# A change to a kernel

A Trainium2 kernel in raw Bass. Each change is traced through the code before it is run; then its result is given, and at the end why.

## The inputs

From the reference program:

~~~python
kernel_name = 'mk_xattn_seq_d4_seqx_r4_f4b385'
~~~

The reference program's inputs, by name, type and shape:

~~~text
x: float32 [8, 112, 256]
ctx_768: float32 [8, 375, 192]
mask_BxS_bf0: bool [8, 112]
mask_BxS2_bf0: bool [8, 375]
L0_xattn_Wq1: float32 [256, 1024]
L0_xattn_Wk1: float32 [256, 1024]
L0_xattn_Wv1: float32 [256, 1024]
L0_xattn_Wo1: float32 [1024, 256]
L0_xattn_bo1: float32 [256]
L0_xattn_Wq2: float32 [256, 1024]
L0_xattn_Wk2: float32 [192, 1024]
L0_xattn_Wv2: float32 [192, 1024]
L0_xattn_Wo2: float32 [1024, 256]
L0_xattn_bo2: float32 [256]
L0_xattn_Wp: float32 [256, 2048]
L0_xattn_bp: float32 [2048]
L0_xattn_Wf: float32 [1024, 256]
L0_xattn_bf: float32 [256]
L0_xattn_g1: float32 [256]
L0_xattn_b1: float32 [256]
L0_xattn_g2: float32 [256]
L0_xattn_b2: float32 [256]
L0_xattn_g3: float32 [256]
L0_xattn_b3: float32 [256]
L1_xattn_wq1: float32 [256, 1024]
L1_xattn_wk1: float32 [256, 1024]
L1_xattn_wv1: float32 [256, 1024]
L1_xattn_wo1: float32 [1024, 256]
L1_xattn_bo1: float32 [256]
L1_xattn_wq2: float32 [256, 1024]
L1_xattn_wk2: float32 [192, 1024]
L1_xattn_wv2: float32 [192, 1024]
L1_xattn_wo2: float32 [1024, 256]
L1_xattn_bo2: float32 [256]
L1_xattn_w_ff1: float32 [256, 2048]
L1_xattn_b_ff1: float32 [2048]
L1_xattn_w_ff2: float32 [1024, 256]
L1_xattn_b_ff2: float32 [256]
L1_xattn_ln1_g: float32 [256]
L1_xattn_ln1_b: float32 [256]
L1_xattn_ln2_g: float32 [256]
L1_xattn_ln2_b: float32 [256]
L1_xattn_ln3_g: float32 [256]
L1_xattn_ln3_b: float32 [256]
L2_xattn_Wq: float32 [256, 1024]
L2_xattn_Wk: float32 [192, 1024]
L2_xattn_Wv: float32 [192, 1024]
L2_xattn_Wo: float32 [1024, 256]
L2_xattn_bo: float32 [256]
L2_xattn_gamma: float32 [256]
L2_xattn_beta: float32 [256]
L3_xattn_ln1_w: float32 [256]
L3_xattn_ln1_b: float32 [256]
L3_xattn_qkv_w: float32 [256, 768]
L3_xattn_qkv_b: float32 [768]
L3_xattn_proj_w: float32 [256, 256]
L3_xattn_proj_b: float32 [256]
L3_xattn_ln2_w: float32 [256]
L3_xattn_ln2_b: float32 [256]
L3_xattn_q_w: float32 [256, 256]
L3_xattn_q_b: float32 [256]
L3_xattn_k_w: float32 [192, 256]
L3_xattn_k_b: float32 [256]
L3_xattn_v_w: float32 [192, 256]
L3_xattn_v_b: float32 [256]
L3_xattn_out_w: float32 [256, 256]
L3_xattn_out_b: float32 [256]
L3_xattn_ln3_w: float32 [256]
L3_xattn_ln3_b: float32 [256]
L3_xattn_mlp1_w: float32 [256, 1024]
L3_xattn_mlp1_b: float32 [1024]
L3_xattn_mlp2_w: float32 [1024, 256]
L3_xattn_mlp2_b: float32 [256]
~~~

## The kernel

This version passes the check below. Parts that the changes do not touch are left out, as marked.

~~~python
from collections import namedtuple
from contextlib import ExitStack
import numpy as np
import concourse.bass as bass
from concourse import mybir
B, T, C = 8, 112, 256
S2, E = 375, 192
SP = S2 + 1
KM = S2 // 3
H = 16
PAIR = 2 * T
NPAIR = B // 2
CHUNK = 4 * T
EPS = 1e-5
MASKED = -1e38
LAG_T, LAG_A = 2, 3
WO_AFTER, LNH_AFTER, LNT_AFTER = 1.1, 2.5, 3.1
NP_, WQ = 4, 512
Stage = namedtuple("Stage", "i self_ small ln res q k v o items loop_items end_items qscale escale nscale")
def make_stages():
    W = 1024
    L0s = dict(i=0, self_=True, small=False, ln=0, res=0, q=(0, 0, W), k=(1, 0, W), v=(2, 0, W), o=(3, 0, C),
# ... lines 23 to 36 left out
FF = namedtuple("FF", "value gate out ln res bias act early late")
FFS = {
    1: FF(2, 3, 0, 2, 2, 0, "erf", ((11, 4), (12, 5), (13, 1)), (14, 2)),
    3: FF(1, 2, 4, 5, 5, 16, "tanh", ((22, 0), (23, 3), (24, 5)), (25, 1)),
    6: FF(None, 5, 1, 9, 9, 32, "erf", (), None),
}
FIRST_ITEMS = ((0, 0), (1, 1), (2, 2), (3, 3))
N_LN = 10
Ev = namedtuple("Ev", "kind st a b par batch n seg prev", defaults=(None,) * 7)
def affine(c0, c1=0):
    return (c0, c1)
def at(c, p, plus=0):
    return c[0] + plus + c[1] * p if c[1] else c[0] + plus
DONE_KINDS = {"q": "q_lo", "k": "k_lo", "v": "v_ready", "wo": "x_ready", "ff2": "x_ready", "lnt": "hT_ready",
              "ffg": "gelu_ready", "ffa": "hid_ready"}
class Shape:
    def __init__(self, st):
        self.G = 4 if st.self_ else 1
        self.NU = H // self.G
        self.HPT = 4 if st.small else 2
        self.NT = H // self.HPT
        self.M = 32 if st.small else 64
        self.keys = T if st.self_ else S2
        self.KT = 1 if st.self_ else 3
        self.krows = T if st.self_ else KM
        self.VH = H * self.M // 512
        self.NV = self.VH * self.KT
        self.NO = 1 if st.small else 2
def build_schedule():
    stages = make_stages()
    shapes = [Shape(s) for s in stages]
    base = {"u": [0], "k": [0], "q": [0], "v": [0], "a": [0], "m": [0]}
    for s, sh in zip(stages, shapes):
# ... lines 70 to 74 left out
        base["m"].append(base["m"][-1] + (B if s.small else 0))
    def kv_pieces(st, tb, tp, with_k, with_q):
        sh = shapes[st.i]
        qs = [Ev("q", st, a=t, batch=tp) for t in range(sh.NT)] if with_q else []
        ks = [Ev("k", st, a=t, batch=tp if st.self_ else tb) for t in range(sh.NT)] if with_k else []
        vs = [Ev("v", st, a=hf, b=m, batch=tb) for hf in range(sh.VH) for m in range(sh.KT)]
        return qs, ks, vs
    def pair_events(st, last):
        sh = shapes[st.i]
        out = []
        def put(time, kind, **kw):
            out.append((time, Ev(kind, st, **kw)))
        for par in range(2):
            t0 = par * sh.NU
            me, nxt, nxt_pair = affine(par, 2), affine(par + 1, 2), affine(1, 1)
            for u in range(sh.NU):
                put(t0 + u, "scores", a=u, par=par, batch=me)
                put(t0 + u + 1, "norm", a=u, par=par, batch=me)
                put(t0 + u + LAG_T + .4, "trans", a=u, par=par, batch=me)
                put(t0 + u + LAG_A + .8, "av", a=u, par=par, batch=me)
                per = sh.NU // sh.NO
                if u % per == per - 1:
                    put(t0 + u + LAG_A + .85, "ao", a=u // per, par=par, batch=me)
            end = t0 + sh.NU - 1 + LAG_A
            put(end + 1 + WO_AFTER, "wo", a=st.res, b=st.res < N_LN - 1, par=par, batch=me)
            put(end + 1 + LNH_AFTER, "lnh", a=st.res + 1, par=par, batch=me)
            put(end + 1 + LNT_AFTER, "lnt", a=st.res + 1, par=par, batch=me)
            if st.i == 0:
                put(t0 + 1.5, "ctx", par=par, batch=me)
            if not (last and par == 1):
                put(t0 + (LAG_A - 2 if st.self_ else LAG_A + 3), "src", par=par, batch=nxt)
                if st.small:
                    put(t0 + sh.NU / 2, "mask", par=par + 1, batch=nxt)
                if st.self_:
                    for hf in range(sh.VH):
                        put(t0 + LAG_A + .2 + .4 * hf, "v", a=hf, b=0, par=par, batch=nxt)
                else:
                    for t in range(sh.NT):
                        ready = (t + 1) * sh.HPT - 1 + .2
                        at_ = max(ready, LAG_A + 4.2 + t) if sh.NT == 8 else ready
                        put(t0 + at_, "k", a=t, par=par, batch=nxt)
                    for m in range(sh.KT):
                        if st.small:
                            put(t0 + 8.6 + 2 * m, "v", a=0, b=m, par=par, batch=nxt)
                        else:
                            put(t0 + LAG_A + 9.6 + 1.5 * m, "v", a=0, b=m, par=par, batch=nxt)
                            put(end + .9 + m, "v", a=1, b=m, par=par, batch=nxt)
            if par == 1 and not last:
                for t in range(sh.NT):
                    if not st.self_:
                        put(t0 + (t + 1) * sh.HPT - 1 + .6, "q", a=t, par=par, batch=nxt_pair)
                    else:
                        step = 1 if st.small else .75
                        put(t0 + .2 + step * t, "q", a=t, par=par, batch=nxt_pair)
                        put(t0 + .55 + step * t, "k", a=t, par=par, batch=nxt_pair)
        for n, (i, slot) in enumerate(st.loop_items):
            put(sh.NU / 4 + n * sh.NU / 2, "w", a=i, b=slot, par=0, batch=affine(0, 1))
        if last:
            n = len(st.end_items) * 4
            for m, (i, slot) in enumerate((i, c) for i in st.end_items for c in range(4)):
                put(LAG_A + 1 + m * (2 * sh.NU - LAG_A - 2) / n, "w", a=i[0], b=i[1], par=0, batch=affine(slot))
        return out
    segments = []
    def prologue(st):
        qs, ks, vs = kv_pieces(st, affine(0), affine(0), True, True)
        zero = [Ev("zero", st, batch=affine(0))] if st.small and st.self_ else []
        mask = [Ev("mask", st, par=0, batch=affine(0))] if st.small else []
        return zero + mask + [e for pair in zip(qs, ks) for e in pair] + vs
    def in_turn(events, t0=0.0, step=1.0):
        return [(t0 + step * i, e) for i, e in enumerate(events)]
    segs = []
    first = [Ev("w", stages[0], a=i, b=s, batch=affine(c)) for i, s in FIRST_ITEMS[:2] for c in range(4)]
    for b in range(B):
        first.append(Ev("ln0", stages[0], a=0, par=b % 2, batch=affine(b)))
        first.append(Ev("lnh", stages[0], a=0, par=b % 2, batch=affine(b)))
        first.append(Ev("lnt", stages[0], a=0, par=b % 2, batch=affine(b)))
        if b == 1:
            first += [Ev("w", stages[0], a=i, b=s, batch=affine(c)) for i, s in FIRST_ITEMS[2:] for c in range(4)]
    first.append(Ev("src", stages[0], batch=affine(0)))
    first += prologue(stages[0])
    segs.append((0, 1, in_turn(first)))
    for st in stages:
        L = 2 * shapes[st.i].NU
        normal = pair_events(st, False)
        now = [(t, e) for t, e in normal if t < L]
        left = [(t - L, e._replace(par=e.par - 2, batch=(e.batch[0] - e.batch[1], e.batch[1]))) for t, e in normal if t >= L]
        segs.append((0, 1, now))
        segs.append((1, 3, now + left))
        final = pair_events(st, True) + left
        direct = st.i not in FFS and st.i + 1 < len(stages)
        follow = prologue(stages[st.i + 1]) if direct and st.self_ else []
        if follow:
            final += [(L - .5, Ev("src", follow[0].st, batch=affine(0)))]
            kv = [e for e in follow if e.kind != "v"]
            final += in_turn(kv, L + .2, .4) + in_turn([e for e in follow if e.kind == "v"], L + LAG_A + 2.2, .4)
        segs.append((3, 4, final))
        ev = []
        if st.res + 2 < N_LN:
            ev.append(Ev("bo", st, a=st.res + 2, par=0, batch=affine(0)))
        if st.i in FFS:
            ff = FFS[st.i]
            for c in range(2):
                for t in range(8):
                    ev.append(Ev("ffg", st, a=t, b=c))
                    if ff.value is not None:
                        ev.append(Ev("ffa", st, a=t, b=c))
                    if c == 0 and ff.early and t < 6:
                        ev += [Ev("w", st, a=i, b=s, batch=affine(q))
                               for i, s in ff.early[t // 2:t // 2 + 1] for q in (2 * (t % 2), 2 * (t % 2) + 1)]
                for j in range(4):
                    b = 4 * c + j
                    ev.append(Ev("ff2", st, a=ff.res, b=j, par=b % 2, batch=affine(b)))
                    if ff.res < N_LN - 1 and j:
                        ev.append(Ev("lnh", st, a=ff.res + 1, par=(b - 1) % 2, batch=affine(b - 1)))
                        ev.append(Ev("lnt", st, a=ff.res + 1, par=(b - 1) % 2, batch=affine(b - 1)))
                if ff.res < N_LN - 1:
                    ev.append(Ev("lnh", st, a=ff.res + 1, par=1, batch=affine(4 * c + 3)))
                    ev.append(Ev("lnt", st, a=ff.res + 1, par=1, batch=affine(4 * c + 3)))
            if ff.res + 2 < N_LN:
                ev.append(Ev("bo", st, a=ff.res + 2, par=0, batch=affine(0)))
            if ff.late:
                ev += [Ev("w", st, a=ff.late[0], b=ff.late[1], batch=affine(q)) for q in range(4)]
        if st.i + 1 < len(stages) and not follow:
            ev.append(Ev("src", stages[st.i + 1], batch=affine(0)))
            ev += prologue(stages[st.i + 1])
        if ev:
            segs.append((3, 4, in_turn(ev)))
    def made_by(e):
        sh = shapes[e.st.i]
        b0, b1 = e.batch or (0, 0)
        if e.kind in ("q", "k"):
            n = affine(base[e.kind][e.st.i] + sh.NT * b0 + e.a + 1, sh.NT * b1)
        elif e.kind == "v":
            n = affine(base["v"][e.st.i] + sh.NV * b0 + e.a * sh.KT + e.b + 1, sh.NV * b1)
        elif e.kind in ("wo", "ff2", "lnt"):
            n = affine(8 * e.a + b0 + 1, b1)
        else:
            n = affine(16 * sorted(FFS).index(e.st.i) + 8 * e.b + e.a + 1)
        return DONE_KINDS[e.kind], n
# ... lines 214 to 226 left out
        before = {k: affine(made[k] - made_here[k] * p0 * looped, made_here[k] * looped) for k in made}
# ... lines 228 to 265 left out
ITEM_OF = {
# ... lines 267 to 270 left out
FF_ITEMS = {1: (8, 9, 10), 3: (19, 20, 21), 6: (None, 30, 31)}
def program(nc, x_in, ctxT, wts, lnp, bo, bff, bsm, mask_s, mask_x, out):
    F32, F32R, I32, U8 = mybir.dt.float32, mybir.dt.float32r, mybir.dt.int32, mybir.dt.uint8
    ACT, ALU, AX = mybir.ActivationFunctionType, mybir.AluOpType, mybir.AxisListType
    stages, shapes, base, segments, item_done = build_schedule()
    with ExitStack() as ctx:
        def sb(name, shape, dt=F32):
            return ctx.enter_context(nc.sbuf_tensor(name, shape, dt))
        def sem(name):
            return ctx.enter_context(nc.semaphore(name))
        x = sb("x", [T, B, C])
        hT_hi, hT_lo = sb("hT_hi", [128, 2, B * T], F32R), sb("hT_lo", [128, 2, B * T], F32R)
        W = sb("W", [128, 6, 2, 2048], F32R)
        wraw = sb("wraw", [128, 2, WQ])
        KS = sb("KS", [128, H, SP], F32R)
        V = sb("V", [128, 3, 1024])
        QH, QL = sb("QH", [128, H, PAIR], F32R), sb("QL", [128, H, PAIR], F32R)
        AOT_hi, AOT_lo = sb("AOT_hi", [128, 8, T], F32R), sb("AOT_lo", [128, 8, T], F32R)
        P = sb("P", [128, NP_, CHUNK])
        PT = sb("PT", [128, 2, CHUNK])
        src = sb("src", [128, 3 * SP], F32R)
# ... lines 292 to 303 left out
        bn6, mv = sb("bn6", [T, 6]), sb("mv", [T, 2, 2])
        ve, rstd, mhalf = sb("ve", [T, 2]), sb("rstd", [T, 2]), sb("mhalf", [T, 1])
        ctx_split = nc.dram_tensor("ctx_split", [B, 128, 3 * SP], F32).ap()
        def bank(name):
            return ctx.enter_context(nc.psum_tensor(name, [128, 512], F32))
        pS = [bank("pS0"), bank("pS1")]
        pT = [bank("pT0"), bank("pT1")]
        pO = [bank("pO0"), bank("pO1")]
        pG = [bank("pG0"), bank("pG1")]
        consts_in = sem("consts_in")
        x_in_sem = sem("x_in_sem")
        bo_in = sem("bo_in")
        craw_in = sem("craw_in")
        ctx_out = sem("ctx_out")
        src_in = sem("src_in")
        mask_in = [sem("mask_in0"), sem("mask_in1")]
        wraw_in = [sem("wraw_in0"), sem("wraw_in1")]
        out_done = sem("out_done")
        const_ready = sem("const_ready")
        ident0 = sem("ident0")
        w_hi, w_lo = sem("w_hi"), sem("w_lo")
# ... lines 325 to 327 left out
        scored = sem("scored")
# ... lines 329 to 337 left out
        q_zero = sem("q_zero")
# ... lines 339 to 344 left out
        ln_stats, ln_mv = sem("ln_stats"), sem("ln_mv")
        ln_ve, ln_rstd = sem("ln_ve"), sem("ln_rstd")
        ln_h = sem("ln_h")
        hT_hi_ready, ln_full, hT_ready = sem("hT_hi_ready"), sem("ln_full"), sem("hT_ready")
        mask_f, mask_ready = sem("mask_f"), sem("mask_ready")
        block = ctx.enter_context(nc.Block())
        def unit(e, p, u=None):
            sh = shapes[e.st.i]
            u = e.a if u is None else u
            return at(affine(base["u"][e.st.i] + e.par * sh.NU + u, 2 * sh.NU), p)
        def unit_ring(e, u=None):
            return (e.a if u is None else u) % 4
        def of_batch(e, p, per):
            return at(affine(per * e.batch[0], per * e.batch[1]), p)
        def k_tiles_before(e, p):
            sh = shapes[e.st.i]
            step = sh.NT if e.st.self_ else 2 * sh.NT
            off = 0 if e.st.self_ else e.par * sh.NT
            return at(affine(base["k"][e.st.i] + off, step), p)
        def wait(eng, s, n):
            if type(n) is int and n <= 0:
                return
            eng.wait_ge(s, n)
        def wait_apart(eng, s, n):
            if type(n) is not int:
                n = eng.to_reg(n)
            elif n <= 0:
                return
            eng.wait_ge(const_ready, 1)
            eng.wait_ge(s, n)
        def side(e):
            return e.par % 2
        def v_column(e, parity):
            return 512 * parity if e.st.small and not e.st.self_ else 0
        def bank_of(e):
            return e.n[0] % 2
        def walk(eng, emit, delays={}):
            for p0, p1, timed in segments:
                events = [e for _, e in sorted(timed, key=lambda x: x[0] + delays.get(x[1].kind, 0))]
                if p1 - p0 > 1:
                    with eng.Fori(p0, p1) as p:
                        for e in events:
                            emit(e, p)
                else:
                    for e in events:
                        emit(e, p0)
        def w_view(slot, hl, col, n):
            return W[:, slot, hl, col:col + n]
        def hidden(buf):
            return buf[:, :, :].rearrange("p h n -> p (h n)")[:, 0:8 * CHUNK].rearrange("p (t n) -> p t n", t=8)
        def k_rewritable(e, p):
            st = e.st
            sh = shapes[st.i]
            if e.batch[1] == 0:
                return base["u"][st.i]
            last_unit = (e.a * sh.HPT + sh.HPT - 1) // sh.G
            if e.kind == "q" or st.self_:
                return at(affine(base["u"][st.i] + (2 * e.batch[0] - 1) * sh.NU + last_unit + 1, 2 * sh.NU), p)
            return at(affine(base["u"][st.i] + (e.batch[0] - 1) * sh.NU + last_unit + 1, 2 * sh.NU), p)
        def ff_before(st):
            done = [FFS[i].res for i in FFS if i < st.i]
            return 8 * (max(done) + 1) if done else 0
        def gelu_buf(i):
            return P[:, :, :].rearrange("p a n -> p (a n)")[:, i * CHUNK:(i + 1) * CHUNK]
        @block.sync
        def _(sp):
            sp.dma_start(lnp_sb[:, :, :, :], lnp).then_inc(consts_in, 16)
            sp.dma_start(bff_sb[:, :], bff).then_inc(consts_in, 16)
            sp.dma_start(bsm_sb[:, :, :], bsm).then_inc(consts_in, 16)
            sp.dma_start(x[:, :, :], x_in).then_inc(x_in_sem, 16)
            for i in range(2):
                sp.dma_start(bo_b[:, i, :], bo[i:i + 1, :].broadcast_to([T, C])).then_inc(bo_in, 16)
            def emit(e, p):
                st = e.st
                if e.kind == "w":
                    buf = e.n[0] % 2
                    if e.n[1] or e.n[0] > 1:
                        wait_apart(sp, w_lo, at(e.n, p, -1))
                    col = at(affine(e.batch[0] * WQ, e.batch[1] * WQ), p)
                    sp.dma_start(wraw[:, buf, :], wts[e.a, :, bass.ds(col, WQ)]).then_inc(wraw_in[buf], 16)
                elif e.kind == "src":
                    wait_apart(sp, v_ready, base["v"][st.i] + of_batch(e, p, shapes[st.i].NV))
                    sh = shapes[st.i]
                    if st.self_:
                        wait_apart(sp, hT_ready, 8 * st.ln + of_batch(e, p, 1) + 1)
                        sv = src[:, 0:4 * T].bitcast(F32).rearrange("p (a k t) -> p a k t", a=2, k=2)
                        tok = of_batch(e, p, T)
                        sp.dma_start(sv[:, 0, :, :], hT_hi[:, :, bass.ds(tok, T)].bitcast(F32)).then_inc(src_in, 16)
                        sp.dma_start(sv[:, 1, :, :], hT_lo[:, :, bass.ds(tok, T)].bitcast(F32)).then_inc(src_in, 16)
                    else:
                        wait_apart(sp, k_lo, base["k"][st.i] + of_batch(e, p, sh.NT))
                        sp.wait_ge(ctx_out, 16 * (B - 1) if st.i == 1 and e.batch == affine(0) else 16 * B)
                        n = 3 * SP // 2
                        for h in range(2):
                            sp.dma_start(src[:, h * n:(h + 1) * n].bitcast(F32),
                                         ctx_split[bass.ds(of_batch(e, p, 1), 1), :, h * n:(h + 1) * n]
                                         .rearrange("a p n -> (a p) n")).then_inc(src_in, 16)
                elif e.kind == "mask":
                    words = shapes[st.i].keys // 4 if st.self_ else SP // 4
                    wait_apart(sp, maxed, base["u"][st.i] if e.batch[1] == 0 else unit(e, p, -shapes[st.i].NU))
                    msrc = mask_s if st.self_ else mask_x
                    sp.dma_start(mask_words[:, side(e), 0:words],
                                 msrc[bass.ds(of_batch(e, p, 1), 1), :].broadcast_to([T, words])).then_inc(mask_in[side(e)], 16)
                elif e.kind == "ctx":
                    b = of_batch(e, p, 1)
                    wait_apart(sp, ctx_lo, b)
                    wait_apart(sp, ctx_lo2, b)
                    sp.dma_start(craw[:, :, :], ctxT[:, bass.ds(b, 1), :, :].rearrange("p b k t -> p (b k) t")).then_inc(craw_in, 16)
                    wait_apart(sp, ctx_lo, b + 1)
                    wait_apart(sp, ctx_lo2, b + 1)
                    sp.dma_start(ctx_split[bass.ds(b, 1), :, :].rearrange("a p n -> (a p) n"),
                                 cst[:, :, :].rearrange("p a n -> p (a n)")).then_inc(ctx_out, 16)
                if e.kind == "ff2" and st.i == 6:
                    sp.wait_ge(x_ready, 8 * e.a + e.batch[0] + 1)
                    b = e.batch[0]
                    sp.dma_start(out[:, b, :], x[:, b, :]).then_inc(out_done, 16)
                if e.kind == "bo":
                    sp.wait_ge(x_ready, 8 * (e.a - 1))
                    sp.dma_start(bo_b[:, e.a % 2, :], bo[e.a:e.a + 1, :].broadcast_to([T, C])).then_inc(bo_in, 16)
            walk(sp, emit)
            sp.wait_ge(out_done, 16 * B)
        @block.tensor
        def _(pe):
            def mm(o, l, r, first, last):
                return nc.tensor.matmul(o, l, r, start=first, stop=last)
            def accumulate(o, passes):
                for i, (l, r) in enumerate(passes):
                    ins = mm(o, l, r, i == 0, i == len(passes) - 1)
                return ins
            done = {"q_lo": q_lo, "k_lo": k_lo, "v_ready": v_ready, "x_ready": x_ready, "hT_ready": hT_ready,
                    "gelu_ready": gelu_ready, "hid_ready": hid_ready}
            def piece_start(e, p):
                for name, n in e.prev or ():
                    if n != affine(0):
                        wait(pe, done[name], at(n, p))
            seen = set()
            def weights_ready(item):
                if item not in seen:
                    seen.add(item)
                    pe.wait_ge(w_lo, item_done[item])
            pe.wait_ge(const_ready, 1)
            def emit(e, p):
# ... lines 487 to 527 left out
                elif e.kind == "scores":
                    U = unit(e, p)
# ... lines 530 to 547 left out
                elif e.kind == "trans":
                    U = unit(e, p)
# ... lines 550 to 555 left out
                elif e.kind == "av":
                    U = unit(e, p)
# ... lines 558 to 560 left out
                    if e.a % per == 0:
                        A = at(affine(base["a"][st.i] + e.par * sh.NO + o, 2 * sh.NO), p)
# ... lines 563 to 621 left out
        def _(act):
            act.wait_ge(consts_in, 48)
            def emit(e, p):
# ... lines 625 to 627 left out
                if e.kind == "q":
# ... lines 629 to 639 left out
                    else:
                        act.activation(QH[0:64, 2 * e.a, :], g[0:64, 0:PAIR], ACT.Copy, scale=st.qscale)
                        act.activation(QH[64:128, 2 * e.a + 1, :], g[64:128, 0:PAIR], ACT.Copy, scale=st.qscale).then_inc(q_hi, 1)
                        act.activation(QH[0:64, 2 * e.a + 1, :], g[64:128, 0:PAIR], ACT.Copy, scale=st.qscale).then_inc(q_dup, 1)
                elif e.kind == "k":
                    n = PAIR if st.self_ else SP
                    act.wait_ge(pieces, at(e.n, p, 1))
                    wait(act, scored, k_rewritable(e, p))
                    if e.batch[1] == 0:
                        wait(act, x_ready, ff_before(st))
# ... lines 650 to 655 left out
                elif e.kind == "v":
# ... lines 657 to 668 left out
                    col = e.a * 512 + v_column(e, e.batch[0] % 2)
                    act.activation(V[0:sh.krows, slot, col:col + 512], g[0:sh.krows, :], ACT.Copy).then_inc(v_ready, 1)
                elif e.kind == "scores":
                    U = unit(e, p)
                    act.wait_ge(maxed, U + 1)
                    if not st.small:
                        wait(act, transposed, U - NP_ + 1)
                    for i in range(sh.G):
                        n = sh.keys
# ... lines 678 to 682 left out
                elif e.kind == "trans":
                    U = unit(e, p)
# ... lines 685 to 688 left out
                elif e.kind == "ao":
                    per = sh.NU // sh.NO
                    act.wait_ge(attended, unit(e, p, (e.a + 1) * per - 1) + 1)
                    wait(act, x_ready, 8 * st.res + of_batch(e, p, 1))
                    ob = pO[e.a if sh.NO == 2 else side(e)]
                    if st.small:
# ... lines 695 to 707 left out
                elif e.kind == "ffg":
                    ff = FFS[st.i]
                    N = 16 * sorted(FFS).index(st.i) + 8 * e.b + e.a
# ... lines 711 to 721 left out
                            act.wait_ge(attended, base["u"][st.i + 1])
                    fn = ACT.Gelu if ff.act == "erf" else ACT.Gelu_apprx_tanh
                    act.activation(o, g[:, 0:CHUNK], fn, bias=bff_sb[:, col:col + 1]).then_inc(gelu_ready, 1)
            walk(act, emit, dict(scores=.65, trans=.1, q=.15, k=.15, v=.15, ao=.2, lnt=.2))
        @block.vector
        def _(dve):
            dve.wait_ge(consts_in, 48)
            dve.wait_ge(const_ready, 1)
            def split_w(e, p):
                buf = e.n[0] % 2
                dve.wait_ge(wraw_in[buf], at(affine(16 * (e.n[0] // 2 + 1), 16 * (e.n[1] // 2)), p))
                wait(dve, pieces, at(e.seg, p))
                col = at(affine(e.batch[0] * WQ, e.batch[1] * WQ), p)
                dve.tensor_copy(W[:, e.b, 0, bass.ds(col, WQ)], wraw[:, buf, :]).then_inc(w_hi, 1)
            def layer_norm(e, p, group):
                n = 8 * group + of_batch(e, p, 1)
                xb = x[:, bass.ds(of_batch(e, p, 1), 1), :].rearrange("p a n -> p (a n)")
                if group:
                    wait_apart(dve, x_ready, n - 7)
                dve.bn_stats(bn6[:, :], xb).then_inc(ln_stats, 1)
                wait_apart(dve, ln_stats, n + 1)
                dve.bn_aggr(mv[:, side(e), :], bn6[:, :]).then_inc(ln_mv, 1)
            def residual(e, p, ps):
                r = 8 * e.a + of_batch(e, p, 1)
                xb = x[:, bass.ds(of_batch(e, p, 1), 1), :].rearrange("p a n -> p (a n)")
                dve.wait_ge(bo_in, 16 * (e.a + 1) if e.a else 32)
                wait(dve, x_ready, r)
                dve.tensor_tensor(tmp[0:T, :], ps, bo_b[:, e.a % 2, :], ALU.add).then_inc(res_tmp, 1)
                dve.wait_ge(res_tmp, r + 1)
                dve.tensor_tensor(xb, xb, tmp[0:T, :], ALU.add).then_inc(x_ready, 1)
            def emit(e, p):
# ... lines 753 to 755 left out
                g = pG[bank_of(e)] if isp else None
                if e.kind == "w":
                    split_w(e, p)
                elif e.kind == "ln0":
                    if e.batch[0] == 0:
                        dve.wait_ge(x_in_sem, 16)
                    layer_norm(e, p, 0)
                elif e.kind == "q":
                    Q = at(affine(base["q"][st.i] + sh.NT * e.batch[0] + e.a, sh.NT * e.batch[1]), p)
# ... lines 765 to 772 left out
                    else:
                        D = at(affine(base["q"][st.i] + sh.NT * e.batch[0] + e.a, sh.NT * e.batch[1]), p)
                        dve.wait_ge(q_dup, D + 1)
                        if st.i == 0 and e.batch[1] == 0:
                            dve.wait_ge(q_zero, 1)
                        dve.scalar_tensor_tensor(QL[0:64, 2 * e.a, :], g[0:64, 0:PAIR], st.qscale,
                                                 QH[0:64, 2 * e.a, :].bitcast(F32), ALU.mult, ALU.subtract)
                        dve.scalar_tensor_tensor(QL[64:128, 2 * e.a + 1, :], g[64:128, 0:PAIR], st.qscale,
                                                 QH[64:128, 2 * e.a + 1, :].bitcast(F32), ALU.mult, ALU.subtract)
                        dve.tensor_copy(QH[64:128, 2 * e.a, :], QH[0:64, 2 * e.a, :].bitcast(F32)).then_inc(q_lo, 1)
                elif e.kind == "k":
                    n = PAIR if st.self_ else SP
                    K = at(affine(base["k"][st.i] + sh.NT * e.batch[0] + e.a, sh.NT * e.batch[1]), p)
                    dve.wait_ge(k_hi, K + 1)
                    if st.small:
                        dve.scalar_tensor_tensor(KS[:, 4 + e.a, 0:n], g[:, 0:n], bsm_sb[:, 1 if st.self_ else 4, e.a:e.a + 1],
                                                 KS[:, e.a, 0:n].bitcast(F32), ALU.add, ALU.subtract).then_inc(k_lo, 1)
                    else:
                        dve.tensor_tensor(KS[64:128, 2 * e.a, 0:n], g[0:64, 0:n], KS[0:64, 2 * e.a, 0:n].bitcast(F32), ALU.subtract)
                        dve.tensor_tensor(KS[0:64, 2 * e.a + 1, 0:n], g[64:128, 0:n], KS[64:128, 2 * e.a + 1, 0:n].bitcast(F32),
                                          ALU.subtract).then_inc(k_lo, 1)
                elif e.kind == "scores":
                    U = unit(e, p)
                    r = unit_ring(e)
                    (wait_apart if st.small else wait)(dve, scored, U + 1)
                    ps = pS[e.a % 2][0:T, 0:sh.G * sh.keys]
                    if not st.small:
# ... lines 800 to 820 left out
                elif e.kind == "norm":
                    U = unit(e, p)
# ... lines 823 to 825 left out
                elif e.kind == "ao":
                    A = at(affine(base["a"][st.i] + e.par * sh.NO + e.a, 2 * sh.NO), p)
# ... lines 828 to 847 left out
                elif e.kind == "lnh":
# ... lines 849 to 851 left out
                    dve.tensor_scalar(hn[:, side(e), :], xb, mv[:, side(e), 0:1], rstd[:, side(e):side(e) + 1],
                                      ALU.subtract, ALU.mult).then_inc(ln_h, 1)
                elif e.kind == "lnt":
                    n = 8 * e.a + of_batch(e, p, 1)
# ... lines 856 to 862 left out
                    dve.tensor_tensor(hT_lo[:, :, bass.ds(tok, T)], full[:, :, :], hT_hi[:, :, bass.ds(tok, T)].bitcast(F32),
                                      ALU.subtract).then_inc(hT_ready, 1)
                elif e.kind in ("ffg", "ffa"):
                    ff = FFS[st.i]
# ... lines 867 to 869 left out
                    N = 16 * k + 8 * e.b + e.a
# ... lines 871 to 879 left out
                    if e.b == 0 and e.a == 0:
                        dve.wait_ge(scored, base["u"][st.i + 1])
                    if e.b == 1 and e.a == 0:
                        dve.wait_ge(x_ready, 8 * ff.res + 4)
                    hid = PT[:, N % 2, :]
                    dve.tensor_copy(hidden(KS)[:, e.a, :], hid).then_inc(hid_hi, 1)
                    dve.wait_ge(hid_hi, N + 1)
                    dve.tensor_tensor(hidden(QH)[:, e.a, :], hid, hidden(KS)[:, e.a, :].bitcast(F32), ALU.subtract).then_inc(hid_lo, 1)
            walk(dve, emit, dict(scores=.3, norm=.35, q=.3, k=.3, ao=.3, wo=.2, lnt=.3, w=.3))
        @block.gpsimd
        def _(pool):
            pool.memset(ident[:, :], 0.0).then_inc(ident0, 1)
# ... lines 892 to 898 left out
            pool.wait_ge(ident0, 4)
            pool.memset(QL[:, :, :].bitcast(F32), 0.0).then_inc(q_zero, 1)
            def rstd_of(e, p, group):
                n = 8 * group + of_batch(e, p, 1)
                wait_apart(pool, ln_mv, n + 1)
                pool.tensor_scalar(ve[:, side(e):side(e) + 1], mv[:, side(e), 1:2], EPS, None, ALU.add).then_inc(ln_ve, 1)
                pool.wait_ge(ln_ve, n + 1)
                pool.tensor_tensor(rstd[:, side(e):side(e) + 1], ve[:, side(e):side(e) + 1], mhalf[:, :], ALU.pow).then_inc(ln_rstd, 1)
            def emit(e, p):
                st = e.st
                sh = shapes[st.i]
                if e.kind == "zero":
                    pool.wait_ge(scored, base["u"][st.i])
                    pool.memset(QH[:, :, :].bitcast(F32), 0.0).then_inc(q_zero, 1)
                    pool.memset(QL[:, :, :].bitcast(F32), 0.0).then_inc(q_zero, 1)
                elif e.kind == "w":
                    wait_apart(pool, w_hi, at(e.n, p, 1))
                    buf = e.n[0] % 2
                    col = at(affine(e.batch[0] * WQ, e.batch[1] * WQ), p)
                    pool.tensor_tensor(W[:, e.b, 1, bass.ds(col, WQ)], wraw[:, buf, :],
                                       W[:, e.b, 0, bass.ds(col, WQ)].bitcast(F32), ALU.subtract).then_inc(w_lo, 1)
                elif e.kind == "norm":
                    U = unit(e, p)
                    r = unit_ring(e)
                    wait_apart(pool, recip, U + 1)
                    for i in range(sh.G):
                        n = sh.keys
                        o = P[0:T, r, i * n:(i + 1) * n]
                        ins = pool.tensor_scalar(o, o, rinv[:, r, i:i + 1], st.nscale, ALU.mult, ALU.mult)
                    ins.then_inc(normed, 1)
                elif e.kind == "ln0":
                    rstd_of(e, p, 0)
                elif e.kind in ("wo", "ff2") and e.a < N_LN - 1:
                    rstd_of(e, p, e.a + 1)
                elif e.kind == "ctx":
                    b = of_batch(e, p, 1)
                    wait_apart(pool, craw_in, 16 * b + 16)
                    wait_apart(pool, ctx_out, 16 * b)
                    for i in range(2):
                        ins = pool.tensor_scalar(cst[:, 2 * i, :].bitcast(F32R), craw[:, i, :], 1.0, 1.0, ALU.mult, ALU.mult)
                    ins.then_inc(ctx_hi, 1)
                    wait_apart(pool, ctx_hi, b + 1)
                    pool.tensor_tensor(cst[:, 1, :].bitcast(F32R), craw[:, 0, :], cst[:, 0, :], ALU.subtract).then_inc(ctx_lo, 1)
                elif e.kind == "mask":
                    m = at(affine(base["m"][st.i] + e.batch[0], e.batch[1]), p)
                    keys = sh.keys
                    wait_apart(pool, mask_in[side(e)], at(affine(8 * base["m"][st.i] + 16 * (e.par // 2 + 1), 16 * (e.batch[1] // 2)), p))
                    wait_apart(pool, maxed, base["u"][st.i] if e.batch[1] == 0 else unit(e, p, -sh.NU))
                    mf = maskf[:, side(e), 0:keys]
                    ins = pool.tensor_scalar(mf, mask_words[:, side(e), :].bitcast(U8)[:, 0:keys], MASKED, 1.0, ALU.mult, ALU.mult).then_inc(mask_f, 1)
                    wait_apart(pool, mask_f, m + 1)
                    if st.self_:
                        pool.tensor_tensor(mf, mf, causal[:, :], ALU.add).then_inc(mask_ready, 1)
                    else:
                        pool.tensor_scalar(mf, mf, 1.0, 1.0, ALU.mult, ALU.mult).then_inc(mask_ready, 1)
            walk(pool, emit, dict(norm=.4, wo=.5, w=.3))
def pack_weights(g):
    def k256(w):
        return w.reshape(2, 128, 1024).transpose(1, 0, 2).reshape(128, 2048)
    def k192(w):
        return np.concatenate([w[:128], np.concatenate([w[128:], w[128:]], 0)], 1)
    def o1024(w):
        return w.reshape(8, 128, 256).transpose(1, 0, 2).reshape(128, 2048)
    def pad_heads(w):
        k = w.shape[0]
        return np.concatenate([w.reshape(k, 16, 16), np.zeros((k, 16, 16), w.dtype)], 2).reshape(k, 512)
    def pad_rows(w):
        return np.concatenate([w.reshape(16, 16, 256), np.zeros((16, 16, 256), w.dtype)], 1).reshape(4, 128, 256) \
            .transpose(1, 0, 2).reshape(128, 1024)
    def tiles(w):
        return w.reshape(2, 128, w.shape[1]).transpose(1, 0, 2).reshape(128, 2 * w.shape[1])
    L0, L1, L2, L3 = ("L%d_xattn_" % i for i in range(4))
    qkv = g[L3 + "qkv_w"]
    items = [k256(g[L0 + "Wq1"]), k256(g[L0 + "Wk1"]), k256(g[L0 + "Wv1"]), o1024(g[L0 + "Wo1"]),
             k256(g[L0 + "Wq2"]), k192(g[L0 + "Wk2"]), k192(g[L0 + "Wv2"]), o1024(g[L0 + "Wo2"]),
             k256(g[L0 + "Wp"][:, :1024]), k256(g[L0 + "Wp"][:, 1024:]), o1024(g[L0 + "Wf"]),
             k256(g[L1 + "wq1"]), k256(g[L1 + "wk1"]), k256(g[L1 + "wv1"]), o1024(g[L1 + "wo1"]),
             k256(g[L1 + "wq2"]), k192(g[L1 + "wk2"]), k192(g[L1 + "wv2"]), o1024(g[L1 + "wo2"]),
             k256(g[L1 + "w_ff1"][:, :1024]), k256(g[L1 + "w_ff1"][:, 1024:]), o1024(g[L1 + "w_ff2"]),
             k256(g[L2 + "Wq"]), k192(g[L2 + "Wk"]), k192(g[L2 + "Wv"]), o1024(g[L2 + "Wo"]),
             k256(np.concatenate([pad_heads(qkv[:, :256]), pad_heads(qkv[:, 256:512])], 1)),
             np.concatenate([tiles(pad_heads(qkv[:, 512:])), pad_rows(g[L3 + "proj_w"])], 1),
             np.concatenate([tiles(pad_heads(g[L3 + "q_w"])), pad_rows(g[L3 + "out_w"])], 1),
             np.concatenate([k192(pad_heads(g[L3 + "k_w"])), k192(pad_heads(g[L3 + "v_w"]))], 1),
             k256(g[L3 + "mlp1_w"]), o1024(g[L3 + "mlp2_w"])]
    return np.stack(items)
def kernel(**inputs):
# ... lines 986 to 989 left out
    def cols(v):
        return v.reshape(-1, 128).T
    def small(v):
        return cols(np.concatenate([v.reshape(16, 16), np.zeros((16, 16), v.dtype)], 1).reshape(512))
    def words(m):
        m = np.ascontiguousarray(m).view(np.uint8)
        return np.concatenate([m, np.zeros((B, -m.shape[1] % 4), np.uint8)], 1).view(np.int32)
    norms = [(L0 + "g1", L0 + "b1"), (L0 + "g2", L0 + "b2"), (L0 + "g3", L0 + "b3"),
             (L1 + "ln1_g", L1 + "ln1_b"), (L1 + "ln2_g", L1 + "ln2_b"), (L1 + "ln3_g", L1 + "ln3_b"),
             (L2 + "gamma", L2 + "beta"), (L3 + "ln1_w", L3 + "ln1_b"), (L3 + "ln2_w", L3 + "ln2_b"), (L3 + "ln3_w", L3 + "ln3_b")]
    lnp = np.stack([np.stack([cols(g[a]), cols(g[b])]) for a, b in norms]).transpose(2, 0, 1, 3)
    bo = np.stack([g[n] for n in (L0 + "bo1", L0 + "bo2", L0 + "bf", L1 + "bo1", L1 + "bo2", L1 + "b_ff2", L2 + "bo",
                                  L3 + "proj_b", L3 + "out_b", L3 + "mlp2_b")])
# ... lines 1003 to 1014 left out
    aps = [nc.dram_tensor(k, v.shape, mybir.dt.from_np(v.dtype), kind="ExternalInput").ap() for k, v in arrays.items()]
    out = nc.dram_tensor("out", (T, B, C), mybir.dt.float32, kind="ExternalOutput").ap()
# ... lines 1017 to 1020 left out
~~~

## The check

Each version is built for the chip and then run in the instruction-level simulator with its race detector on. The run must end, and the outputs must be finite and agree with the reference within bounds. A version can fail by a data race, a semaphore race, a deadlock, NaN or inf, wrong values, a read of memory that it has not written, or a refusal by the build. The simulator fills memory that was never written with NaN and refuses most reads of bytes that still belong to an earlier tile.

## Change 1, to the kernel above

~~~diff
--- before.py
+++ after.py
@@ -14,6 +14,7 @@
 EPS = 1e-5
 MASKED = -1e38
 LAG_T, LAG_A = 2, 3
+FOLLOW_STEP = .4
 WO_AFTER, LNH_AFTER, LNT_AFTER = 1.1, 2.5, 3.1
 NP_, WQ = 4, 512
 Stage = namedtuple("Stage", "i self_ small ln res q k v o items loop_items end_items qscale escale nscale")
@@ -41,6 +42,7 @@
     6: FF(None, 5, 1, 9, 9, 32, "erf", (), None),
 }
 FIRST_ITEMS = ((0, 0), (1, 1), (2, 2), (3, 3))
+FIRST_CHUNKS = 12
 N_LN = 10
 Ev = namedtuple("Ev", "kind st a b par batch n seg prev", defaults=(None,) * 7)
 def affine(c0, c1=0):
@@ -143,62 +145,82 @@
     def in_turn(events, t0=0.0, step=1.0):
         return [(t0 + step * i, e) for i, e in enumerate(events)]
     segs = []
-    first = [Ev("w", stages[0], a=i, b=s, batch=affine(c)) for i, s in FIRST_ITEMS[:2] for c in range(4)]
-    for b in range(B):
-        first.append(Ev("ln0", stages[0], a=0, par=b % 2, batch=affine(b)))
-        first.append(Ev("lnh", stages[0], a=0, par=b % 2, batch=affine(b)))
-        first.append(Ev("lnt", stages[0], a=0, par=b % 2, batch=affine(b)))
-        if b == 1:
-            first += [Ev("w", stages[0], a=i, b=s, batch=affine(c)) for i, s in FIRST_ITEMS[2:] for c in range(4)]
-    first.append(Ev("src", stages[0], batch=affine(0)))
-    first += prologue(stages[0])
+    def load(st, item, slot):
+        return [Ev("w", st, a=item, b=slot, batch=affine(c)) for c in range(4)]
+    def norm_of(st, group, b):
+        return [Ev(kind, st, a=group, par=b % 2, batch=affine(b)) for kind in ("lnh", "lnt")]
+    s0 = stages[0]
+    qs, ks, vs = kv_pieces(s0, affine(0), affine(0), True, True)
+    w_first = [load(s0, i, slot) for i, slot in FIRST_ITEMS]
+    ln_first = [Ev("ln0", s0, a=0, par=b, batch=affine(b)) for b in range(2)] + norm_of(s0, 0, 0) + norm_of(s0, 0, 1)
+    first = ln_first[:2] + w_first[0][:1] + ln_first[2:4] + w_first[0][1:2] + ln_first[4:] + w_first[0][2:] + w_first[1] + w_first[2]
+    first.append(Ev("src", s0, batch=affine(0)))
+    first += prologue(s0)
     segs.append((0, 1, in_turn(first)))
+    ln_rest = []
+    for b in range(2, B):
+        t = .25 + (b - 2) * 1.2
+        ln_rest.append((t, Ev("ln0", s0, a=0, par=b % 2, batch=affine(b))))
+        ln_rest += [(t + .5, norm_of(s0, 0, b)[0]), (t + 1.0, norm_of(s0, 0, b)[1])]
+    ln_rest += [(1.2 + c, e) for c, e in enumerate(w_first[3])]
     for st in stages:
         L = 2 * shapes[st.i].NU
         normal = pair_events(st, False)
         now = [(t, e) for t, e in normal if t < L]
         left = [(t - L, e._replace(par=e.par - 2, batch=(e.batch[0] - e.batch[1], e.batch[1]))) for t, e in normal if t >= L]
-        segs.append((0, 1, now))
+        segs.append((0, 1, now + (ln_rest if st.i == 0 else [])))
         segs.append((1, 3, now + left))
         final = pair_events(st, True) + left
-        direct = st.i not in FFS and st.i + 1 < len(stages)
-        follow = prologue(stages[st.i + 1]) if direct and st.self_ else []
-        if follow:
-            final += [(L - .5, Ev("src", follow[0].st, batch=affine(0)))]
-            kv = [e for e in follow if e.kind != "v"]
-            final += in_turn(kv, L + .2, .4) + in_turn([e for e in follow if e.kind == "v"], L + LAG_A + 2.2, .4)
+        after = stages[st.i + 1] if st.i + 1 < len(stages) else None
+        follow = prologue(after) if after else []
+        qk = [e for e in follow if e.kind in ("q", "k", "zero", "mask")]
+        v_first = [e for e in follow if e.kind == "v"]
+        src_first = Ev("src", after, batch=affine(0)) if after else None
+        bias_next = Ev("bo", st, a=st.res + 2, par=0, batch=affine(0)) if st.res + 2 < N_LN else None
+        drain = L + LAG_A + .85
+        if bias_next:
+            final.append((drain + 5, bias_next))
+        if st.i not in FFS:
+            final += [(L - .5, src_first)]
+            final += in_turn(qk, L + .2, FOLLOW_STEP) + in_turn(v_first, max(drain, L + .2 + FOLLOW_STEP * (len(qk) - 2)), .4)
+            segs.append((3, 4, final))
+            continue
+        ff = FFS[st.i]
+        glu = ff.value is not None
+        def first_product(c, t0, step):
+            out = []
+            for t in range(8):
+                out.append((t0 + t * step, Ev("ffg", st, a=t, b=c)))
+                if glu:
+                    out.append((t0 + (t + .5) * step, Ev("ffa", st, a=t, b=c)))
+            return out
+        def norms(c, t0, step):
+            out = []
+            if ff.res < N_LN - 1:
+                for j in range(4):
+                    lnh, lnt = norm_of(st, ff.res + 1, 4 * c + j)
+                    out += [(t0 + step * j, lnh), (t0 + step * j + .6 * step, lnt)]
+            return out
+        final += first_product(0, drain + .02, .8)
         segs.append((3, 4, final))
         ev = []
-        if st.res + 2 < N_LN:
-            ev.append(Ev("bo", st, a=st.res + 2, par=0, batch=affine(0)))
-        if st.i in FFS:
-            ff = FFS[st.i]
-            for c in range(2):
-                for t in range(8):
-                    ev.append(Ev("ffg", st, a=t, b=c))
-                    if ff.value is not None:
-                        ev.append(Ev("ffa", st, a=t, b=c))
-                    if c == 0 and ff.early and t < 6:
-                        ev += [Ev("w", st, a=i, b=s, batch=affine(q))
-                               for i, s in ff.early[t // 2:t // 2 + 1] for q in (2 * (t % 2), 2 * (t % 2) + 1)]
-                for j in range(4):
-                    b = 4 * c + j
-                    ev.append(Ev("ff2", st, a=ff.res, b=j, par=b % 2, batch=affine(b)))
-                    if ff.res < N_LN - 1 and j:
-                        ev.append(Ev("lnh", st, a=ff.res + 1, par=(b - 1) % 2, batch=affine(b - 1)))
-                        ev.append(Ev("lnt", st, a=ff.res + 1, par=(b - 1) % 2, batch=affine(b - 1)))
-                if ff.res < N_LN - 1:
-                    ev.append(Ev("lnh", st, a=ff.res + 1, par=1, batch=affine(4 * c + 3)))
-                    ev.append(Ev("lnt", st, a=ff.res + 1, par=1, batch=affine(4 * c + 3)))
-            if ff.res + 2 < N_LN:
-                ev.append(Ev("bo", st, a=ff.res + 2, par=0, batch=affine(0)))
-            if ff.late:
-                ev += [Ev("w", st, a=ff.late[0], b=ff.late[1], batch=affine(q)) for q in range(4)]
-        if st.i + 1 < len(stages) and not follow:
-            ev.append(Ev("src", stages[st.i + 1], batch=affine(0)))
-            ev += prologue(stages[st.i + 1])
-        if ev:
-            segs.append((3, 4, in_turn(ev)))
+        for n, (i, slot) in enumerate(ff.early):
+            ev += [(n * 3.0 + .6 * c, e) for c, e in enumerate(load(st, i, slot))]
+        for c in range(2):
+            t0 = 8.0 * c
+            ev += [(t0 + .1 + j, Ev("ff2", st, a=ff.res, b=j, par=j % 2, batch=affine(4 * c + j))) for j in range(4)]
+            if c == 0:
+                ev += first_product(1, t0 + 3.6, .5)
+        ev += norms(0, 2.35, 1.0)
+        if ff.res + 2 < N_LN:
+            ev.append((12.5, Ev("bo", st, a=ff.res + 2, par=0, batch=affine(0))))
+        if ff.late:
+            ev += [(12.6 + .1 * c, e) for c, e in enumerate(load(st, *ff.late))]
+        ev += norms(1, 10.35, 1.0)
+        if after:
+            ev.append((8.3 if after.self_ else 0.0, src_first))
+            ev += in_turn(qk, 12.2, .2) + in_turn(v_first, 12.3 + .2 * len(qk), .2)
+        segs.append((3, 4, ev))
     def made_by(e):
         sh = shapes[e.st.i]
         b0, b1 = e.batch or (0, 0)
@@ -310,6 +332,17 @@
         pT = [bank("pT0"), bank("pT1")]
         pO = [bank("pO0"), bank("pO1")]
         pG = [bank("pG0"), bank("pG1")]
+        def raw(e):
+            n = e.n[0]
+            if n < FIRST_CHUNKS and e.n[1] == 0:
+                return n % 4, (wraw[:, n % 4, :] if n % 4 < 2 else
+                               P[:, :, :].rearrange("p a n -> p (a n)")[:, (n % 4 - 2) * WQ:(n % 4 - 1) * WQ])
+            return n % 2, wraw[:, n % 2, :]
+        def raw_count(e):
+            n, step = e.n
+            if n < FIRST_CHUNKS and step == 0:
+                return affine(16 * (n // 4 + 1))
+            return affine(16 * ((n - FIRST_CHUNKS) // 2 + 1 + FIRST_CHUNKS // 4), 16 * (step // 2))
         consts_in = sem("consts_in")
         x_in_sem = sem("x_in_sem")
         bo_in = sem("bo_in")
@@ -317,7 +350,7 @@
         ctx_out = sem("ctx_out")
         src_in = sem("src_in")
         mask_in = [sem("mask_in0"), sem("mask_in1")]
-        wraw_in = [sem("wraw_in0"), sem("wraw_in1")]
+        wraw_in = [sem("wraw_in%d" % i) for i in range(4)]
         out_done = sem("out_done")
         const_ready = sem("const_ready")
         ident0 = sem("ident0")
@@ -417,11 +450,10 @@
             def emit(e, p):
                 st = e.st
                 if e.kind == "w":
-                    buf = e.n[0] % 2
-                    if e.n[1] or e.n[0] > 1:
-                        wait_apart(sp, w_lo, at(e.n, p, -1))
+                    buf, view = raw(e)
+                    wait_apart(sp, w_lo, at(e.n, p, -3 if e.n[0] < FIRST_CHUNKS and not e.n[1] else -1))
                     col = at(affine(e.batch[0] * WQ, e.batch[1] * WQ), p)
-                    sp.dma_start(wraw[:, buf, :], wts[e.a, :, bass.ds(col, WQ)]).then_inc(wraw_in[buf], 16)
+                    sp.dma_start(view, wts[e.a, :, bass.ds(col, WQ)]).then_inc(wraw_in[buf], 16)
                 elif e.kind == "src":
                     wait_apart(sp, v_ready, base["v"][st.i] + of_batch(e, p, shapes[st.i].NV))
                     sh = shapes[st.i]
@@ -671,6 +703,8 @@
                 elif e.kind == "scores":
                     U = unit(e, p)
                     act.wait_ge(maxed, U + 1)
+                    if type(U) is int and U == 0:
+                        act.wait_ge(w_lo, FIRST_CHUNKS)
                     if not st.small:
                         wait(act, transposed, U - NP_ + 1)
                     for i in range(sh.G):
@@ -722,20 +756,25 @@
                             act.wait_ge(attended, base["u"][st.i + 1])
                     fn = ACT.Gelu if ff.act == "erf" else ACT.Gelu_apprx_tanh
                     act.activation(o, g[:, 0:CHUNK], fn, bias=bff_sb[:, col:col + 1]).then_inc(gelu_ready, 1)
-            walk(act, emit, dict(scores=.65, trans=.1, q=.15, k=.15, v=.15, ao=.2, lnt=.2))
+            walk(act, emit, dict(scores=.65, trans=.1, q=.15, k=.15, v=.15, ao=.2, lnt=.2, ffg=.15))
         @block.vector
         def _(dve):
             dve.wait_ge(consts_in, 48)
             dve.wait_ge(const_ready, 1)
             def split_w(e, p):
-                buf = e.n[0] % 2
-                dve.wait_ge(wraw_in[buf], at(affine(16 * (e.n[0] // 2 + 1), 16 * (e.n[1] // 2)), p))
+                buf, view = raw(e)
+                dve.wait_ge(wraw_in[buf], at(raw_count(e), p))
                 wait(dve, pieces, at(e.seg, p))
                 col = at(affine(e.batch[0] * WQ, e.batch[1] * WQ), p)
-                dve.tensor_copy(W[:, e.b, 0, bass.ds(col, WQ)], wraw[:, buf, :]).then_inc(w_hi, 1)
+                dve.tensor_copy(W[:, e.b, 0, bass.ds(col, WQ)], view).then_inc(w_hi, 1)
+                if e.n[0] < FIRST_CHUNKS and not e.n[1]:
+                    dve.wait_ge(w_hi, e.n[0] + 1)
+                    dve.tensor_tensor(W[:, e.b, 1, bass.ds(col, WQ)], view, W[:, e.b, 0, bass.ds(col, WQ)].bitcast(F32),
+                                      ALU.subtract).then_inc(w_lo, 1)
             def layer_norm(e, p, group):
                 n = 8 * group + of_batch(e, p, 1)
                 xb = x[:, bass.ds(of_batch(e, p, 1), 1), :].rearrange("p a n -> p (a n)")
+                wait_apart(dve, ln_mv, n)
                 if group:
                     wait_apart(dve, x_ready, n - 7)
                 dve.bn_stats(bn6[:, :], xb).then_inc(ln_stats, 1)
@@ -756,6 +795,9 @@
                 g = pG[bank_of(e)] if isp else None
                 if e.kind == "w":
                     split_w(e, p)
+                elif e.kind == "zero":
+                    dve.wait_ge(scored, base["u"][st.i])
+                    dve.memset(QH[:, :, :].bitcast(F32), 0.0).then_inc(q_zero, 1)
                 elif e.kind == "ln0":
                     if e.batch[0] == 0:
                         dve.wait_ge(x_in_sem, 16)
@@ -885,7 +927,7 @@
                     dve.tensor_copy(hidden(KS)[:, e.a, :], hid).then_inc(hid_hi, 1)
                     dve.wait_ge(hid_hi, N + 1)
                     dve.tensor_tensor(hidden(QH)[:, e.a, :], hid, hidden(KS)[:, e.a, :].bitcast(F32), ALU.subtract).then_inc(hid_lo, 1)
-            walk(dve, emit, dict(scores=.3, norm=.35, q=.3, k=.3, ao=.3, wo=.2, lnt=.3, w=.3))
+            walk(dve, emit, dict(scores=.3, norm=.35, q=.3, k=.3, ao=.3, wo=.2, lnt=.3, w=.3, ffg=.3, ffa=.3, ff2=.2))
         @block.gpsimd
         def _(pool):
             pool.memset(ident[:, :], 0.0).then_inc(ident0, 1)
@@ -909,11 +951,12 @@
                 sh = shapes[st.i]
                 if e.kind == "zero":
                     pool.wait_ge(scored, base["u"][st.i])
-                    pool.memset(QH[:, :, :].bitcast(F32), 0.0).then_inc(q_zero, 1)
                     pool.memset(QL[:, :, :].bitcast(F32), 0.0).then_inc(q_zero, 1)
                 elif e.kind == "w":
+                    buf = e.n[0] % 2
+                    if e.n[0] < FIRST_CHUNKS and not e.n[1]:
+                        return
                     wait_apart(pool, w_hi, at(e.n, p, 1))
-                    buf = e.n[0] % 2
                     col = at(affine(e.batch[0] * WQ, e.batch[1] * WQ), p)
                     pool.tensor_tensor(W[:, e.b, 1, bass.ds(col, WQ)], wraw[:, buf, :],
                                        W[:, e.b, 0, bass.ds(col, WQ)].bitcast(F32), ALU.subtract).then_inc(w_lo, 1)
@@ -951,7 +994,7 @@
                         pool.tensor_tensor(mf, mf, causal[:, :], ALU.add).then_inc(mask_ready, 1)
                     else:
                         pool.tensor_scalar(mf, mf, 1.0, 1.0, ALU.mult, ALU.mult).then_inc(mask_ready, 1)
-            walk(pool, emit, dict(norm=.4, wo=.5, w=.3))
+            walk(pool, emit, dict(norm=.4, wo=.5, ff2=.5, w=.3))
 def pack_weights(g):
     def k256(w):
         return w.reshape(2, 128, 1024).transpose(1, 0, 2).reshape(128, 2048)
~~~

### Trace

1. The hunks in the diff's order.
- Constants `FOLLOW_STEP` and `FIRST_CHUNKS = 12`.
- Schedule: only batches 0 and 1 are normalised in the first segment. Batches 2 to 7 and weight item 3 move into stage 0's pair 0 (`ln_rest`).
- Every stage's successor prologue is now timed. `bo` moves to `drain + 5`. The first FF product moves into the final attention segment, and `ff2` and `norms` are placed by time.
- `raw` and `raw_count`: four staging buffers for chunks 0 to 11, two of them in `P`. `wraw_in` grows to four semaphores.
- SP `w` waits `w_lo` at n-3 for the first chunks.
- ACT unit 0 waits `w_lo` 12. ACT gets an `ffg` delay.
- DVE `split_w` also subtracts for n < 12 and increments `w_lo`. `layer_norm` gains a wait on `ln_mv`. DVE takes over the `QH` memset of `zero`.
- DVE delays for `ffg`, `ffa` and `ff2`. Pool drops the `QH` memset and the first chunks' subtraction, and gets `ff2=.5`.

2. Staging slots. Can a chunk overwrite its predecessor early? Chunk n < 12 uses buffer n % 4, last used by n-4, and SP waits `w_lo >= n-3`, the count after chunk n-4. Chunk 3 gives 0, so no wait, and its buffer is unused. Chunk 4 waits for 1, chunk 11 for 8. Chunk 12 returns to `wraw` 0, last used by chunk 8 (needs 9), and waits for 11. Closed.

3. DMA counts. Buffer 0 receives chunks 0, 4 and 8, giving 48. Chunk 12 expects 16*(0+1+3) = 64, chunk 14 expects 80. If the loop carries n = (16, 2), trip p=1 is chunk 18 and expects 96+16 = 112: seven loads (0, 4, 8, 12, 14, 16, 18). They agree.

4. `P` as staging. Words 0 to 1023 of 1792 per partition are used. Who writes `P` next? ACT's first exponentials at unit 0. In segment (0,1) `p` is the integer 0, so `type(U) is int and U == 0` holds and `act.wait_ge(w_lo, FIRST_CHUNKS)` is emitted before them. DVE's twelfth subtraction has then read `P`. That line closes it.

5. `w_lo` from two engines. Pool's first increment is for chunk 12 and waits `w_hi` 13. DVE raises that after chunk 11's subtraction in its FIFO queue; the Trainium skill's tensor engine page gives VectorE strict FIFO. No early count is visible. The new DVE subtraction waits `w_hi >= n+1` before reading the high half, as the vector page demands for a same-engine read after write.

6. `ln_rest`. Batch 7 starts at 6.25 and its `lnt` is at 7.25, under L = 8. Stage 0's first `wo` is at 8.1 and falls into the next segment, so group 0 finishes before group 1 and the counts stay in order. Batch 3's `lnt` at 2.45 precedes the next pair's `q` at 4.2. `bn6` is protected by the new `wait_apart(dve, ln_mv, n)`.

7. `q_zero` is now raised by both DVE (`QH`) and Pool (`QL`), unordered with each other. Whether a consumer waits for 2 or for 3 is in left-out lines (629 to 639, 765 to 772). Undecided, so it is not counted as a finding.

8. First FF product in the final segment. For stage 1, `drain` is L+3.85. The last `av` is at L+2.8 and the last `wo` at L+4.1. `dve.wait_ge(scored, base["u"][st.i + 1])` guards `KS` and `QH`. PE's wait for `hT` in `ffg` is left out.

9. FF second segment: how far may `ff2` run ahead of `lnh`? The statistics have two slots: `mv` is [T,2,2] and `rstd` is [T,2], both indexed by `side(e)`, that is `par % 2`. So batch j's `lnh` must read before batch j+2's statistics are written. The old list put `lnh` j-1 right after `ff2` j, one batch of lead.

10. The new times at c = 0: `ff2` at .1+j and `lnh` at 2.35+j. On DVE `ff2` gets +.2 and `lnh` has no delay.
- `ff2` 0 at .3, `ff2` 1 at 1.3, `ff2` 2 at 2.3.
- `lnh` 0 at 2.35, then `ff2` 3 at 3.3, `lnh` 1 at 3.35.
So batch 2 is handled on DVE before `lnh` of batch 0. The same holds at c = 1: 10.3 against 10.35.

11. Does the `ff2` event make the statistics there? DVE's `ff2` body is left out. Pool, printed, runs `rstd_of(e, p, e.a + 1)` for each `ff2`, which waits `ln_mv >= n+1`; that count comes only from `layer_norm`. The `ln0` branch calls it apart from `lnh`, and group 0 uses the same `lnh`, so the call is not in `lnh`. Three lines of `lnh` are hidden, but a wait there cannot hold back the earlier batch 2 work on DVE.

12. Consequence for `mv`. `dve.bn_aggr(mv[:, side(e), :], ...)` of batch 2 writes `mv` slot 0, then `lnh` 0 reads slot 0 and subtracts batch 2's mean. That is a wrong value in program order.

13. Consequence for `rstd`. Pool for batch 2 waits `ln_mv` n+3 (n being batch 0's number), then writes `ve` slot 0, then `rstd` slot 0 by `ALU.pow`. Nothing in `rstd_of` waits for `ln_h`. DVE's `lnh` 0 reads `rstd` slot 0, needing only batch 0's `ln_rstd`. Formerly the order came through DVE's queue: `lnh` 0 issued before the `bn_aggr` that Pool awaited. Now that `bn_aggr` comes first, so Pool's write and DVE's read are unordered. In the second half Pool's read of `mv` for batch 4 against `bn_aggr` of batch 6 loses its ordering as well.

14. `bo` at L+8.85 waits for x_ready 8*(res+1), met by `wo` at L+4.1. In the FF, `bo` at 12.5 follows `ff2` at 11.1. No cycle appears.

15. Ranking. The lost two-slot distance in stage 1's FF occurs on every schedule. It gives an unordered Pool write and DVE read of `rstd`, and wrong means besides; the detector should report the race before outputs are compared. The `q_zero` doubt comes later and depends on unseen lines. The forecast is a data race.

Verdict before the run: it fails with a data race (chance of passing: 14 in 100).

### Result

The version failed with a data race.

~~~text
RaceCondition: Single-core race (core 0)
READ(mv) without proper synchronization with prior op WRITE(mv) which is DVE instruction #1016, but this READ is only synchronized with DVE instructions through #1015.
Prior Instruction I-24310 : DVE BNStatsAggregate wait:S[ln_stats]>=27 out=[dt.float32@mv_set:[[4, 112], [1, 2]]] in=[dt.float32@bn6_set:[[6, 112], [1, 6]]]  update:S[ln_mv]++1
Current Instruction I-24312 : DVE TensorScalarPtr wait:S[ln_rstd]>=25 out=[dt.float32@hn_set:[[512, 112], [1, 256]]] in=[dt.float32@x_set:[[2048, 112], [1, 256]], dt.float32@mv_set:[[4, 112], [1, 1]], dt.float32@rstd_set:[[2, 112], [1, 1]]] op0=AluOpType.subtract reverse0=False op1=AluOpType.mult reverse1=False apply_transpose=False is_tensor_scalar_addr=False is_scalar_tensor_tensor=False is_tensor_tensor_scan=False negate_second_output=False  update:S[ln_h]++1
~~~

## Trying a fix

Step 12 found this. `wait:S[ln_stats]>=27` makes the prior `BNStatsAggregate` batch 2 of group 3 (n = 26). The current instruction's `wait:S[ln_rstd]>=25` makes it batch 0's `lnh` (n = 24), reading the same `mv` slot. `norms(0, 2.35, 1.0)` and `norms(1, 10.35, 1.0)` set it off.

~~~diff
--- before.py
+++ after.py
@@ -212,10 +212,10 @@
             if c == 0:
                 ev += first_product(1, t0 + 3.6, .5)
-        ev += norms(0, 2.35, 1.0)
+        ev += norms(0, 2.28, 1.0)
         if ff.res + 2 < N_LN:
             ev.append((12.5, Ev("bo", st, a=ff.res + 2, par=0, batch=affine(0))))
         if ff.late:
             ev += [(12.6 + .1 * c, e) for c, e in enumerate(load(st, *ff.late))]
-        ev += norms(1, 10.35, 1.0)
+        ev += norms(1, 10.28, 1.0)
         if after:
             ev.append((8.3 if after.self_ else 0.0, src_first))
~~~

On DVE, `lnh` 0 sorts at 2.28, ahead of `ff2` 2 at 2.3, and every later pair keeps that gap; the second half has 10.28 against 10.3. Each `mv` and `rstd` slot is read before its refill starts. The shift of .07 leaves `lnt` in the same gaps between the products, so bank turns should hold. The main risk is a hidden second fault: the split `q_zero` count, or the earlier prologues whose waits are left out. Chance of passing: 66 in 100.

The patched version passed the check.

The run confirms that the whole change passes with `lnh` placed at 2.28 and 10.28; the patched version was not run on a chip. The patch cures the fault by order in DVE's queue, with no wait added, and gives up none of the change. It leaves a margin of .02, so a small cut in the `ff2` time or in its DVE delay would bring the fault back. The check called for no other edit. The `q_zero` doubt was not tested alone.

## Why change 1 failed

The deciding rule comes from the code: `mv` has two slots, `sb("mv", [T, 2, 2])`, chosen by `side(e)`, so one later batch's statistics at most may be made before a batch is consumed. The old order, `lnh` b-1 right after `ff2` b, kept it.

A chip could give wrong values with the failing version. If `bn_aggr` has landed, batch 0 is normalised with batch 2's mean; the Trainium skill's vector page says that a same-engine read after write without a wait may be stale.

The trace in hindsight. Steps 9 to 12 decided it.

Step 15 is off on the pair: "It gives an unordered Pool write and DVE read of `rstd`", with the detector expected to report that race. The reported pair is DVE's `bn_aggr` write and `lnh` read of `mv`, which step 12 called only "a wrong value in program order". The `rstd` pair of step 13 follows from the printed waits but was not reported; the patched version orders it, as `lnh` 0 now precedes the `bn_aggr` that Pool awaits.

Step 11 inferred, around left-out lines, that `ff2` calls `layer_norm`; the message bears it out. Step 7's `q_zero` doubt rested on left-out lines; the patched version keeps the change's `q_zero` lines and passes in the simulator.

To carry over. When events are moved to explicit times, add each engine's delay and compare each reader of a two-slot buffer with the writer two batches later, on that engine's own sorted order. Where the two are on different engines, look for the wait that orders them.
